# A change to a kernel

A Trainium2 kernel in raw Bass. Each change is traced through the code before it is run; then its result is given, and at the end why.

## The inputs

From the reference program:

~~~python
kernel_name = 'mk_xattn_ffn_d1_seqx_r8_2634f3'
~~~

The reference program's inputs, by name, type and shape:

~~~text
x: float32 [32, 56, 256]
ctx_2048: float32 [32, 1500, 256]
mask_BxS2_bf1: bool [32, 1500]
L0_xattn_Wq: float32 [256, 256]
L0_xattn_Wk: float32 [256, 64]
L0_xattn_Wv: float32 [256, 64]
L0_xattn_Wo: float32 [256, 256]
L0_ffn_gate_w: float32 [256, 32]
L0_ffn_wg: float32 [32, 256, 96]
L0_ffn_wu: float32 [32, 256, 96]
L0_ffn_wd: float32 [32, 96, 256]
L0_ffn_sg: float32 [256, 192]
L0_ffn_su: float32 [256, 192]
L0_ffn_sd: float32 [192, 256]
~~~

## The kernel

This version passes the check below. Parts that the changes do not touch are left out, as marked.

~~~python
from contextlib import ExitStack
import numpy as np
import concourse.bass as bass
from concourse import mybir
F32 = mybir.dt.float32
BF16 = mybir.dt.bfloat16
U8 = mybir.dt.uint8
F32R = mybir.dt.float32r
ALU = mybir.AluOpType
ACT = mybir.ActivationFunctionType
AX_X = mybir.AxisListType.X
B, NQ, D = 32, 56, 256
NK = 1500
G, J, DH = 4, 4, 16
H = G * J
T = B * NQ
NT = T // 128
BLK = 448
NBLK = T // BLK
TM = BLK // 4
NM = T // TM
E, TOPK, FE, FS = 32, 6, 96, 192
HID = E * FE + FS
NH = -(-HID // 128)
HP = NH * 128
EPS = 1e-5
THIRD = [(0, 512), (512, 512), (1024, NK - 1024)]
CHUNK = [(c, min(128, NK - c)) for c in range(0, NK, 128)]
NC = len(CHUNK)
QH = H * NQ
TQ = 2 * NQ
NU = 3 * 2 * G
def batch_order():
    cost = {"st": 36, "pv": 41, "kv": 64, "vt": 22, "last": 41, "mx": 15, "qb": 0, "o": 0, "cx": 0}
    work = []
    for c in range(NC):
        if c == NC - 1:
            work.append(("mx",))
        work.append(("st", c))
        if c == 0:
            work += [("last",), ("o", 0), ("vt", 2)]
        if c in (2, 3, 4):
            work.append(("o", c - 1))
        if c == 5:
            work.append(("qb",))
        if c in KV_STEPS:
            work.append(("kv", KV_STEPS.index(c), 0))
        if c:
            work.append(("pv", c - 1))
        if c in KV_STEPS:
            work.append(("kv", KV_STEPS.index(c), 1))
        if c - 1 in KV_STEPS:
            work.append(("cx", KV_STEPS.index(c - 1)))
        if c in (4, 8):
            work.append(("vt", c // 4 - 1))
    last = sum(cost[w[0]] for w in work) - UNITS_END
    order, done, n = [], 0, 0
    for w in work:
        order.append(w)
        done += cost[w[0]]
        burst = 0
        while n < NU and burst < UNITS_BURST and done >= UNITS_BEGIN + (last - UNITS_BEGIN) * n / (NU - 1):
            order.append(("u", n))
            n += 1
            burst += 1
    assert n == NU
    return order
UNITS_BEGIN, UNITS_END, UNITS_BURST = 80, 330, 2
KV_STEPS = (2, 6, 10)
ORDER = batch_order()
QBANDS = [0, 0, 0, 1, 1, 2]
NBAND = len(QBANDS)
BANDS = NBAND * DH
EXTRA = BANDS
MASKROW = EXTRA + 12
ROWS = MASKROW + 1
MASKED = -2.0 ** 100
PARTS = [(0, 0), (0, 1), (1, 0)]
VSTEPS = [1, 2, 4]
UP = list(range(16, 32)) * 2
CREDIT = 2
def _dram_in(nc, name, shape, dt):
    return nc.dram_tensor(name, shape, dt, kind="ExternalInput").ap()
def build(nc, x_nat, x_tr, ctx_tr, mask, w_q, w_kv, w_o, gate_w, w_moe, c_ident, c_identb, c_krows,
          c_qrows, c_sel, out_tr):
    ctx = ExitStack()
    with ctx:
        def sb(name, shape, dt, scope=ctx):
            return scope.enter_context(nc.sbuf_tensor(name, shape, dt))
        def sem(name):
            return ctx.enter_context(nc.semaphore(name))
        ident = sb("ident", [128, 128], F32)
        identb = sb("identb", [128, 128], BF16)
        wq = sb("wq", [128, 2, D], F32)
        wkv = sb("wkv", [128, 2, 128], F32)
        wo = sb("wo", [128, J, D], F32)
        gate = sb("gate", [128, 2, E], F32)
        attn_scope = ExitStack()
        attn = sb("attn", [128, J, T], F32, attn_scope)
        attn_scope.close()
        x2parts = sb("x2parts", [128, 4, T], F32R)
        x2p = [x2parts[:, 0:2, :], x2parts[:, 2:4, :]]
        stats = sb("stats", [128, NM, 6], F32)
        mv = sb("mv", [128, NM, 2], F32)
        var = sb("var", [128, NM], F32)
        std = sb("std", [128, NM], F32)
        rstd = sb("rstd", [128, NM], F32)
        newt = sb("newt", [128, NM], F32)
        warm = sb("warm", [1, 2], F32)
        att = ExitStack()
        qst = sb("qst", [ROWS, H, T], BF16, att)
        kvin = [sb(f"kvin{p}", [128, 2, NK], F32, att) for p in range(2)]
        kst0 = sb("kst0", [ROWS, G, NK], BF16, att)
        cxp = [[sb(f"cxp{p}{a}", [128, 2, 512], F32R, att) for a in range(2)] for p in range(2)]
        wkvp = [sb(f"wkvp{a}", [128, 2, 128], F32R, att) for a in range(2)]
        early = ExitStack()
        qparts0 = sb("qparts0", [128, 3, T], BF16, early)
        early.close()
        kst = [kst0, sb("kst1", [ROWS, G, NK], BF16, att)]
        kvf = [sb(f"kvf{p}", [128, 512], F32, att) for p in range(2)]
        kparts = [sb(f"kparts{p}", [64, 3, 512], BF16, att) for p in range(2)]
        kres = sb("kres", [64, 512], F32, att)
        vaug = [sb(f"vaug{p}", [128, NC, G, 32], F32, att) for p in range(2)]
        probs = [sb(f"probs{p}", [128, QH], F32, att) for p in range(2)]
        qs = [sb(f"qs{p}", [ROWS, QH], BF16, att) for p in range(2)]
        qb = [sb(f"qb{p}", [ROWS, QH], BF16, att) for p in range(2)]
        zero = sb("zero", [ROWS, 1], BF16, att)
        maxp = sb("maxp", [TQ, 2 * G, 3], F32, att)
        nmax = sb("nmax", [TQ, 2 * G], F32, att)
        nres = sb("nres", [TQ, 2 * G], F32, att)
        nparts = sb("nparts", [TQ, 2 * G, 3], BF16, att)
        maskin = probs[0][:, :].bitcast(U8)[0:B, 0:NK]
        maskb = probs[1][:, :].bitcast(BF16)[0:B, 0:NK]
        qf = [sb(f"qf{p}", [128, BLK], F32, att) for p in range(2)]
        qres = sb("qres", [128, BLK], F32, att)
        ssum, srec = (qf[p][:, 0:224] for p in range(2))
        attn_flat = attn[:, :, :].rearrange("p j t -> p (j t)")
        xnat = attn_flat[:, 0:NT * D].rearrange("p (n d) -> p n d", d=D)
        xnT = attn_flat[:, NT * D:NT * D + 2 * T].rearrange("p (h t) -> p h t", h=2)
        qparts = [qparts0[:, :, :],
                  attn_flat[:, 0:3 * T // 2].bitcast(BF16).rearrange("p (n t) -> p n t", n=3)]
        att.close()
        wmoe = sb("wmoe", [128, NH, 6, 128], F32)
        assert NH * 6 * 128 * 4 <= H * T * 2 + 2 * 2 * NK * 4
        resid = sb("resid", [128, 2, T], F32)
        assert NH * 6 * 128 * 4 + 2 * T * 4 <= H * T * 2 + 2 * 2 * NK * 4 + G * NK * 2 + 2 * 512 * 4
        x1nat = sb("x1nat", [TM, NM, D], F32)
        x2T = [sb(f"x2T{p}", [128, 2, BLK], F32) for p in range(2)]
# ... lines 149 to 165 left out
        stp = [ctx.enter_context(nc.psum_tensor(f"stp{p}", [128, 2, 512], F32)) for p in range(2)]
        sbk = [ctx.enter_context(nc.psum_tensor(f"sbk{p}", [128, 512], F32)) for p in range(2)]
        obk = ctx.enter_context(nc.psum_tensor("obk", [128, 512], F32))
        misc = ctx.enter_context(nc.psum_tensor("misc", [128, 512], F32))
        sbkb = sbk[0][:, :].bitcast(BF16)
        qbank = [stp[0][:, 0, :], stp[0][:, 1, :], stp[1][:, 0, :], stp[1][:, 1, :]]
        k_parts = nc.dram_tensor("k_parts", (2, 3, DH * G, NK), BF16, kind="Internal").ap()
        q_parts = nc.dram_tensor("q_parts", (2, 128, 3, T), BF16, kind="Internal").ap()
        mask_bias = nc.dram_tensor("mask_bias", (B, NK), BF16, kind="Internal").ap()
# ... lines 175 to 196 left out
        wkv_cut = [sem("wkv_high"), sem("wkv_low")]
        cx_cut = [sem("cx_high"), sem("cx_low")]
        kv_ready = sem("kv_ready")
        kv_out = sem("kv_out")
# ... lines 201 to 206 left out
        max_done = sem("max_done")
        nmax_step = sem("nmax_step")
        nmaxT_ready = sem("nmaxT_ready")
        qs_done = sem("qs_done")
        qb_done = sem("qb_done")
        qmax_done = sem("qmax_done")
        st_ready = sem("st_ready")
        exp_done = sem("exp_done")
        pv_ready = sem("pv_ready")
        o_done = sem("o_done")
        norm_step = sem("norm_step")
        y_ready = sem("y_ready")
        res_done = sem("res_done")
        x1t_ready = sem("x1t_ready")
        x1_done = sem("x1_done")
        x2n_done = sem("x2n_done")
        x2t_ready = sem("x2t_ready")
        x2_high = sem("x2_high")
        x2T_done = sem("x2T_done")
        x2_cut = sem("x2_cut")
        lg_ready = sem("lg_ready")
        score_done = sem("score_done")
        chosen_done = sem("chosen_done")
        cp_step = sem("cp_step")
        ct_ready = sem("ct_ready")
        ct_done = sem("ct_done")
        sel_in = sem("sel_in")
        NWP = 4
        WP = [(n * NH // NWP, (n + 1) * NH // NWP) for n in range(NWP)]
        w_in = [sem(f"w_in{n}") for n in range(NWP)]
        gu_ready = sem("gu_ready")
        gu_cut = [sem("gu_high"), sem("gu_low")]
        d_cut = [sem("d_high"), sem("d_low")]
        silu_done = sem("silu_done")
        hid_step = sem("hid_step")
        down_done = sem("down_done")
        out_done = sem("out_done")
        out_sent = sem("out_sent")
        block = ctx.enter_context(nc.Block())
        def first_batch(part):
            part(-2, -1, 0, kv=True)
        def over_batches(eng, part):
            part(-1, -1, 1, kv=True, turn=True)
            part(-1, -1, 1, nxt=True)
            part(0, 0, 0, now=True, nxt=True, turn=True, kv=True)
            part(1, 0, 1, now=True, nxt=True, turn=True, kv=True, end=True)
            with eng.Fori(1, B // 2 - 1) as i:
                for p in range(2):
                    part(2 * i + p, i, p, now=True, nxt=True, turn=True, kv=True, end=True)
            part(B - 2, B // 2 - 1, 0, now=True, nxt=True, turn=True, end=True)
            part(B - 1, B // 2 - 1, 1, now=True, end=True)
            part(B, B // 2, 0, end=True)
        def included(now, nxt, turn, kv, end):
            has = {"st": now, "pv": now, "u": nxt, "qb": nxt, "mx": nxt, "kv": kv, "cx": kv, "last": end, "o": end}
            return [w for w in ORDER if (turn if w == ("vt", 2) else kv if w[0] == "vt" else has[w[0]])]
        def turned_shares(t):
            bank = [stp[1][:, 1, :], stp[0][:, 0, :], sbk[0][:, :], sbk[1][:, :]][t]
            return bank.bitcast(BF16)[0:3 * E, 0:BLK]
        def wait_weights(eng, k):
            for n, (a, _) in enumerate(WP):
                if k == a:
                    eng.wait_ge(w_in[n], 16)
        def after(b, i, p, t):
            n = (t + 1) % 3
            k0, ks = THIRD[n]
            if n:
                return 3 * (b + 2) + n, kvin[p][:, :, k0:k0 + ks], cxp[(p + n) % 2], ks, None
            q = (p + 1) % 2
            return 3 * (b + 3), kvin[q][:, :, k0:k0 + ks], cxp[q], ks, (kvin_in[q], 16 * (i + 2 + p))
        @block.sync
        def _(sync):
            def load_kvin(p):
                sync.dma_start(kvin[p][:, :, :], ctx_tr[p].rearrange("(h p) k -> p h k", p=128)) \
                    .then_inc(kvin_in[p], 16)
            sync.dma_start(maskin, mask).then_inc(mask_in, 16)
            sync.dma_start(xnat, x_nat.rearrange("(n p) d -> p n d", p=128)).then_inc(x_in, 16)
            sync.dma_start(ident[:, :], c_ident).then_inc(wkv_in, 16)
            sync.dma_start(wkv[:, :, :], w_kv.rearrange("(h p) n -> p h n", p=128)).then_inc(wkv_in, 16)
            load_kvin(0)
            sync.dma_start(wq[:, :, :], w_q.rearrange("(h p) n -> p h n", p=128)).then_inc(wq_in, 16)
            sync.dma_start(kst[0][EXTRA:MASKROW, :, :], c_krows).then_inc(rows_in, 16)
            load_kvin(1)
            sync.dma_start(qst[EXTRA:ROWS, :, :], c_qrows).then_inc(rows_in, 16)
            for dst, src in [(identb[:, :], c_identb), (wo[:, :, :], w_o),
                             (gate[:, :, :], gate_w.rearrange("(h p) n -> p h n", p=128))]:
                sync.dma_start(dst, src).then_inc(small_in, 16)
            sync.wait_ge(mask_cut, 1)
            sync.dma_start(mask_bias, maskb).then_inc(mask_out, 16)
            sync.wait_ge(mask_out, 16)
            def part(b, i, p, now=False, nxt=False, turn=False, kv=False, end=False):
                if now and kv:
                    load_ctx(b + 3, (p + 3) % 2)
                for t in range(3 if kv else 0):
                    k0, ks = THIRD[t]
                    k = 3 * (b + 2) + t
                    sync.wait_ge(k_cut, 3 * k + 3)
                    for a, z in [(0, 1), (1, 3)]:
                        if now and a == 1:
                            sync.wait_ge(st_ready, NC * b + 4 * t + 4)
                        sync.dma_start(k_parts[p, a:z, :, k0:k0 + ks].rearrange("n r k -> r n k"),
                                       kparts[(p + t) % 2][:, a:z, 0:ks]).then_inc(kw_done, 16)
                    sync.wait_ge(kw_done, 32 * (k + 1))
                    for band, m in [(0, 3), (3, 2), (5, 1)]:
                        sync.dma_start(kst[p][band * DH:(band + m) * DH, :, k0:k0 + ks],
                                       k_parts[p, 0:m, :, k0:k0 + ks].rearrange("n (d g) k -> (n d) g k", g=G)) \
                            .then_inc(kst_in[p][t], 16)
                    sync.dma_start(kst[p][MASKROW:ROWS, :, k0:k0 + ks],
                                   row(mask_bias, b + 2)[:, k0:k0 + ks].unsqueeze(1).to_broadcast([1, G, ks])) \
                        .then_inc(kst_in[p][t], 16)
                if kv and turn and not now:
                    load_ctx(b + 3, (p + 3) % 2)
            def row(a, r):
                return a[bass.ds(r, 1), :]
            def load_ctx(r, n):
                sync.wait_ge(cx_cut[1], 3 * (r - 1))
                src = ctx_tr[bass.ds(r, 1)].rearrange("o (h p) k -> p (o h) k", p=128)
                sync.dma_start(kvin[n][:, :, :], src).then_inc(kvin_in[n], 16)
            first_batch(part)
            for m in range(2):
                sync.wait_ge(q_cut, 3 * NBLK * (m + 1))
                sync.dma_start(q_parts[m], qparts[m]).then_inc(qw_done, 16)
            sync.wait_ge(qw_done, 32)
            sync.dma_start(kst[1][EXTRA:MASKROW, :, :], c_krows).then_inc(rows_in, 16)
            for m in range(2):
                for band, n in enumerate(QBANDS):
                    sync.dma_start(qst[band * DH:band * DH + DH, m * 8:m * 8 + 8, :],
                                   q_parts[m, :, n].rearrange("(d h) t -> d h t", h=8)).then_inc(qst_in, 16)
            over_batches(sync, part)
            sync.wait_ge(qs_done, B)
            sync.wait_ge(cx_cut[1], 3 * B + 1)
            sync.wait_ge(kvin_in[0], 16 * (B // 2 + 1))
            sync.wait_ge(kvin_in[1], 16 * (B // 2))
            for n, (a, z) in enumerate(WP):
                sync.dma_start(wmoe[:, a:z], w_moe[:, a:z]).then_inc(w_in[n], 16)
            sync.wait_ge(kv_ready, 3 * B)
            sync.wait_ge(st_ready, NC * (B - 1))
            sync.wait_ge(cx_cut[1], 3 * B + 1)
            sync.dma_start(resid[:, :, :], x_tr.rearrange("(h p) t -> p h t", p=128)).then_inc(resid_in, 16)
            sync.wait_ge(norm_step, 4 * B)
            sync.dma_start(sel[:, :], c_sel).then_inc(sel_in, 16)
            with sync.Fori(0, NBLK) as t:
                sync.wait_ge(out_done, t + 1)
                sync.dma_start(out_tr.rearrange("(h p) t -> p h t", p=128)[:, :, bass.ds(t * BLK, BLK)],
                               resid[:, :, bass.ds(t * BLK, BLK)]).then_inc(out_sent, 16)
            sync.wait_ge(out_sent, 16 * NBLK)
        @block.tensor
        def _(pe):
            def turn(src, n, banks, ready, before, base):
                pe.wait_ge(before, base + 2 * n + 2)
                if n >= 2:
                    pe.wait_ge(xt_done, base // 2 + n - 1)
                for a in range(2):
                    for h in range(2):
                        mm = pe.transpose(banks[n % 2][:, h * 256 + a * 128:h * 256 + a * 128 + 128],
                                          src[:, 2 * n + a, h * 128:h * 128 + 128], ident[:, :])
                mm.then_inc(ready, 1)
            def scores(b, p, c):
                k0, ks = CHUNK[c]
                if c == 0:
                    pe.wait_ge(qmax_done, b + 1)
                pe.wait_ge(exp_done, NC * b + c - 1 + CREDIT)
                for g in range(G):
                    mm = pe.matmul(stp[c % 2][0:ks, g // 2, (g % 2) * 224:(g % 2) * 224 + 224],
                                   kst[p][:, g, k0:k0 + ks], qb[p][:, g * 224:g * 224 + 224], start=True, stop=True)
                mm.then_inc(st_ready, 1)
            def values(b, p, c):
                ks = CHUNK[c][1]
                if c == 0:
                    pe.wait_ge(o_done, b + 1)
                if c % 4 == 0:
                    pe.wait_ge(v_done, 4 * b + VSTEPS[c // 4])
                pe.wait_ge(exp_done, NC * b + c + 1 + CREDIT)
                for g in range(G):
                    mm = pe.matmul(obk[32 * g:32 * g + 32, 0:224], vaug[p][0:ks, c, g, :],
                                   probs[c % 2][0:ks, g * 224:g * 224 + 224], start=(c == 0), stop=(c == NC - 1))
                if c == NC - 1:
                    mm.then_inc(pv_ready, 1)
            def unit(b, i, n, u):
                t, q = divmod(u, 2 * G)
                k0, ks = THIRD[t]
                if q == 0:
                    pe.wait_ge(kst_in[n][t], 64 * (i + 1))
                if u == 0:
                    pe.wait_ge(qs_done, b + 1)
                if u >= 2 or not isinstance(b, int) or b > 0:
                    pe.wait_ge(max_done, NU * b + u - 1)
                pe.matmul(sbk[u % 2][0:TQ, 0:ks], qs[n][:, q * TQ:q * TQ + TQ],
                          kst[n][:, q // 2, k0:k0 + ks], start=True, stop=True).then_inc(s_ready, 1)
            def project(b, p, t, h):
                k0, ks = THIRD[t]
                if h == 0:
                    if not isinstance(b, int) or b or t:
                        pe.wait_ge(v_done, 4 * b + (VSTEPS[t - 1] if t else 0))
                    pe.wait_ge(cx_cut[1], 3 * b + t + 1)
                for n, (a, z) in enumerate(PARTS):
                    mm = pe.matmul(misc[:, 0:ks], wkvp[a][:, h, :], cxp[(p + t) % 2][z][:, h, 0:ks],
                                   start=(h == 0 and n == 0), stop=(h == 1 and n == 2))
                if h == 1:
                    mm.then_inc(kv_ready, 1)
            def turn_v(b, p, t):
                pe.wait_ge(kv_out, 2 * (3 * b + t) + 2)
                for a in range(4):
                    ks = CHUNK[4 * t + a][1]
                    mm = pe.transpose(misc[0:ks, a * 128:a * 128 + 128],
                                      kvf[(p + t) % 2][:, a * 128:a * 128 + ks], ident[:, :])
                mm.then_inc(vt_ready, 1)
            def turn_max(b):
                pe.wait_ge(nmax_step, 5 * (b + 1))
                for q in range(2 * G):
                    mm = pe.transpose(sbkb[EXTRA:EXTRA + 3, q * TQ:q * TQ + TQ], nparts[:, q, :],
                                      identb[0:TQ, 0:TQ])
                mm.then_inc(nmaxT_ready, 1)
            def part(b, i, p, now=False, nxt=False, turn=False, kv=False, end=False):
                for w in included(now, nxt, turn, kv, end):
                    if w[0] == "st":
                        scores(b, p, w[1])
                    elif w[0] == "pv":
                        values(b, p, w[1])
                    elif w[0] == "u":
                        unit(b + 1, i + p, (p + 1) % 2, w[1])
                    elif w[0] == "kv":
                        project(b + 2, p, w[1], w[2])
                    elif w[0] == "vt" and w[1] == 2:
                        turn_v(b + 1, (p + 1) % 2, 2)
                    elif w[0] == "vt":
                        turn_v(b + 2, p, w[1])
                    elif w[0] == "mx":
                        turn_max(b + 1)
                    elif w[0] == "last":
                        values(b - 1, (p + 1) % 2, NC - 1)
# ... lines 437 to 439 left out
            for n in range(NT // 2):
                turn(xnat, n, sbk, xt_ready, xn_done, 0)
            pe.wait_ge(xt_done, NT // 2)
            pe.wait_ge(wq_in, 16)
# ... lines 444 to 455 left out
            def project_out(t):
                for h in range(2):
                    if t:
                        pe.wait_ge(res_done, 2 * t - 1 + h)
                    for j in range(J):
                        mm = pe.matmul(stp[0][:, h, 0:BLK], wo[:, j, h * 128:h * 128 + 128],
                                       attn[:, j, t * BLK:t * BLK + BLK], start=(j == 0), stop=(j == J - 1))
                    mm.then_inc(y_ready, 1)
            def turn_x1(t):
                pe.wait_ge(res_done, 2 * (t + 1))
                if t:
                    pe.wait_ge(x1_done, 2 * t)
                for a in range(4):
                    for h in range(2):
                        c0 = t * BLK + a * TM
                        mm = pe.transpose(sbk[a // 2][0:TM, a % 2 * 256 + h * 128:a % 2 * 256 + h * 128 + 128],
                                          resid[:, h, c0:c0 + TM], ident[:, :])
                mm.then_inc(x1t_ready, 1)
            def turn_x2(t):
                pe.wait_ge(x2n_done, 4 * (t + 1))
                if t:
                    pe.wait_ge(x2T_done, 2 * t)
                for a in range(4):
                    for h in range(2):
                        mm = pe.transpose([obk, misc][h][:, a * TM:a * TM + TM],
                                          x1nat[:, 4 * t + a, h * 128:h * 128 + 128], ident[0:TM, 0:TM])
                mm.then_inc(x2t_ready, 1)
            def route(t):
                pe.wait_ge(x2T_done, 2 * (t + 1))
                for a in range(4):
                    for h in range(2):
                        n = 4 * t + a
                        mm = pe.matmul(stp[1][0:TM, 0, n * E:n * E + E], x2T[t % 2][:, h, a * TM:a * TM + TM],
                                       gate[:, h, :], start=(h == 0), stop=(h == 1))
                mm.then_inc(lg_ready, 1)
            def turn_shares(t):
                pe.wait_ge(cp_step, 5 * (t + 1))
                for a in range(4):
                    mm = pe.transpose(turned_shares(t)[:, a * TM:a * TM + TM], cparts[:, 4 * t + a, :],
                                      identb[0:TM, 0:TM])
                mm.then_inc(ct_ready, 1)
# ... lines 497 to 521 left out
            def down(s, k):
                pe.wait_ge(hid_step, 4 * s + 4)
                pe.wait_ge(d_cut[1], s + 1)
                for h in range(2):
                    for n, (a, z) in enumerate(PARTS):
                        mm = pe.matmul([obk, misc][h][:, 0:BLK], wdp[k % 2][a][:, h, :], hidp[k % 2][z][:, :],
                                       start=(k == 0 and n == 0), stop=(k == NH - 1 and n == 2))
                mm.then_inc(down_done, 1)
            def tiles(t, first):
                for k in range(NH):
                    s = NH * t + k
                    if not (first and k < 2):
                        pe.wait_ge(hid_step, 4 * (s - 2) + 2)
                    pe.wait_ge(gu_cut[1], s + 1)
                    for o in range(2):
                        for h in range(2):
                            for n, (a, z) in enumerate(PARTS):
                                pe.matmul(stp[k % 2][:, o, 0:BLK], wgup[k % 2][a][:, 2 * o + h, :],
                                          x2p[z][:, h, bass.ds(t * BLK, BLK)],
                                          start=(h == 0 and n == 0), stop=(h == 1 and n == 2))
                    pe.matmul(sbk[k % 2][:, 0:BLK], sel[:, k * 128:k * 128 + 128], combine[:, bass.ds(t * BLK, BLK)],
                              start=True, stop=True).then_inc(gu_ready, 1)
                    if k == 2 and not first:
                        pe.wait_ge(out_done, t)
                    if not (first and k < 2):
                        down(s - 2, (k - 2) % NH)
            tiles(0, True)
# ... lines 549 to 553 left out
        def _(act):
# ... lines 555 to 559 left out
            def take_v(b, p, t):
                act.wait_ge(vt_ready, 3 * b + t + 1)
                for a, z, ks in ([(0, 4, 128)] if t < 2 else [(0, 3, 128), (3, 4, CHUNK[-1][1])]):
                    nc.scalar.copy(vaug[p][0:ks, 4 * t + a:4 * t + z, :, 0:DH],
                                          misc[0:ks, :].rearrange("k (c w g d) -> k c w g d", w=2, g=G, d=DH)
                                          [:, a:z, 1]).then_inc(v_done, 1)
            def part(b, i, p, now=False, nxt=False, turn=False, kv=False, end=False):
                for w in included(now, nxt, turn, kv, end):
                    if w[0] == "st":
                        c = w[1]
                        ks = CHUNK[c][1]
                        act.wait_ge(st_ready, NC * b + c + 1)
                        nc.scalar.activation(probs[c % 2][0:ks, :].rearrange("k (a n) -> k a n", a=2),
                                             stp[c % 2][0:ks, :, 0:448], ACT.Exp).then_inc(exp_done, 1)
                    elif w[0] == "vt" and w[1] == 2:
                        take_v(b + 1, (p + 1) % 2, 2)
                    elif w[0] == "vt":
                        take_v(b + 2, p, w[1])
                    elif w[0] == "kv" and w[2] == 1:
                        t = w[1]
                        k = 3 * (b + 2) + t
                        n = (p + t) % 2
                        ts = THIRD[t][1]
                        act.wait_ge(kv_ready, k + 1)
                        if not isinstance(k, int) or k >= 2:
                            act.wait_ge(vt_ready, k - 1)
                            act.wait_ge(k_cut, 3 * (k - 1))
                            act.wait_ge(kw_done, 32 * (k - 1))
                        nc.scalar.copy(kparts[n][:, 0, 0:ts], misc[0:64, 0:ts]).then_inc(kv_out, 1)
                        nc.scalar.copy(kvf[n][:, 0:ts], misc[:, 0:ts]).then_inc(kv_out, 1)
                    elif w[0] == "cx":
                        k, src, dst, ks, load = after(b, i, p, w[1])
                        if load:
                            act.wait_ge(*load)
                        if not isinstance(k, int) or k >= 2:
                            act.wait_ge(kv_ready, k - 1)
                        nc.scalar.copy(dst[0][:, :, 0:ks], src).then_inc(cx_cut[0], 1)
            act.wait_ge(wkv_in, 32)
            nc.scalar.copy(wkvp[0][:, :, :], wkv[:, :, :]).then_inc(wkv_cut[0], 1)
            act.wait_ge(kvin_in[0], 16)
            nc.scalar.copy(cxp[0][0][:, :, :], kvin[0][:, :, 0:512]).then_inc(cx_cut[0], 1)
            act.wait_ge(ones_set, 4)
            first_batch(part)
            for n in range(NT // 2):
                act.wait_ge(xt_ready, n + 1)
                nc.scalar.copy(xnT[:, :, n * 256:n * 256 + 256],
                               sbk[n % 2][:, :].rearrange("p (h t) -> p h t", h=2)).then_inc(xt_done, 1)
            for k in range(2 * NBLK):
                m, t = divmod(k, NBLK)
                act.wait_ge(q_ready, k + 1)
                nc.scalar.mul(qparts[m][:, 0, t * BLK:t * BLK + BLK], qbank[t][:, 0:BLK], DH ** -0.5) \
                    .then_inc(q_out, 1)
                if k >= 2:
                    act.wait_ge(q_cut, 3 * (k - 1))
                nc.scalar.mul(qf[k % 2][:, :], qbank[t][:, 0:BLK], DH ** -0.5).then_inc(q_out, 1)
            over_batches(act, part)
            def take_x1(t):
                act.wait_ge(x1t_ready, t + 1)
                for a in range(2):
                    nc.scalar.copy(x1nat[:, 4 * t + 2 * a:4 * t + 2 * a + 2, :],
                                   sbk[a][0:TM, :].rearrange("p (a d) -> p a d", a=2)).then_inc(x1_done, 1)
            def root(t):
                c = slice(4 * t, 4 * t + 4)
                act.wait_ge(var_done, t + 2)
                nc.scalar.activation(std[0:TM, c], var[0:TM, c], ACT.Sqrt).then_inc(std_done, 1)
            def take_x2(t):
                act.wait_ge(x2t_ready, t + 1)
                if t >= 2:
                    act.wait_ge(lg_ready, t - 1)
                    act.wait_ge(x2_cut, t - 1)
                for h in range(2):
                    nc.scalar.copy(x2T[t % 2][:, h, :], [obk, misc][h][:, 0:BLK]).then_inc(x2T_done, 1)
                act.wait_ge(x2T_done, 2 * (t + 1))
                for h in range(2):
                    nc.scalar.copy(x2p[0][:, h, t * BLK:t * BLK + BLK], x2T[t % 2][:, h, :]).then_inc(x2_high, 1)
            def take_scores(t, z):
                act.wait_ge(lg_ready, z)
                nc.scalar.activation(score[:, 4 * t:4 * z, 0:E],
                                     stp[1][0:TM, 0, 4 * t * E:4 * z * E].rearrange("p (n e) -> p n e", e=E),
                                     ACT.Sigmoid).then_inc(score_done, 1)
            def take_shares(t):
                act.wait_ge(ct_ready, t + 1)
                nc.scalar.copy(combine[0:3 * E, t * BLK:t * BLK + BLK], turned_shares(t)).then_inc(ct_done, 1)
            def cut_gu(k):
                nc.scalar.copy(wgup[k % 2][0][:, :, :], wmoe[:, k, 0:4, :]).then_inc(gu_cut[0], 1)
            def cut_d(k):
                nc.scalar.copy(wdp[k % 2][0][:, :, :], wmoe[:, k, 4:6, :]).then_inc(d_cut[0], 1)
            take_x1(0)
            root(0)
            take_x1(1)
            root(1)
            take_x2(0)
            take_x1(2)
            root(2)
            take_x2(1)
            take_x1(3)
            root(3)
            wait_weights(act, 0)
            cut_gu(0)
            cut_gu(1)
            take_x2(2)
            take_scores(0, NBLK - 1)
            take_x2(3)
            take_scores(NBLK - 1, NBLK)
            for t in range(NBLK):
                take_shares(t)
            def tiles(t, first):
                for k in range(NH):
                    act.wait_ge(gu_ready, NH * t + k + 1)
                    nc.scalar.activation(silu[k % 2][:, :], stp[k % 2][:, 0, 0:BLK], ACT.Silu).then_inc(silu_done, 1)
                    if first:
                        wait_weights(act, k + 2)
                    cut_gu((k + 2) % NH)
                    if not (first and k == 0):
                        cut_d((k - 1) % NH)
            tiles(0, True)
            with act.Fori(1, NBLK) as t:
                tiles(t, False)
            act.wait_ge(down_done, NH * NBLK - 2)
            cut_d(NH - 1)
        @block.gpsimd
        def _(pool):
            nc.gpsimd.memset(warm[:, :], 0.0).then_inc(ones_set, 1)
            nc.gpsimd.memset(zero[:, :], 0.0).then_inc(ones_set, 1)
            for n in range(2):
                nc.gpsimd.memset(vaug[n][:, :, :, DH:32], 1.0).then_inc(ones_set, 1)
            def take_q(b, p):
                nc.gpsimd.tensor_tensor(qs[p][:, :].rearrange("r (h q) -> r h q", h=H), qst[:, :, bass.ds(b * NQ, NQ)],
                                        zero[:, :].unsqueeze(2).to_broadcast([ROWS, H, NQ]), ALU.add) \
                    .then_inc(qs_done, 1)
            def part(b, i, p, now=False, nxt=False, turn=False, kv=False, end=False):
                for t in range(3 if kv else 0):
                    k = 3 * (b + 2) + t
                    n = (p + t) % 2
                    ts = THIRD[t][1]
                    pool.wait_ge(kv_out, 2 * k + 2)
                    if not (isinstance(k, int) and k == 0):
                        pool.wait_ge(k_cut, 3 * k)
                    nc.gpsimd.tensor_tensor(kres[:, 0:ts], kvf[n][0:64, 0:ts], kparts[n][:, 0, 0:ts],
                                            ALU.subtract).then_inc(k_cut, 1)
                    nc.gpsimd.tensor_tensor(kparts[n][:, 1, 0:ts], kvf[n][0:64, 0:ts], kparts[n][:, 0, 0:ts],
                                            ALU.subtract).then_inc(k_cut, 1)
                    pool.wait_ge(k_cut, 3 * k + 2)
                    nc.gpsimd.tensor_tensor(kparts[n][:, 2, 0:ts], kres[:, 0:ts], kparts[n][:, 1, 0:ts],
                                            ALU.subtract).then_inc(k_cut, 1)
                    k, src, dst, ks, _ = after(b, i, p, t)
                    pool.wait_ge(cx_cut[0], k + 1)
                    nc.gpsimd.tensor_tensor(dst[1][:, :, 0:ks], src, dst[0][:, :, 0:ks], ALU.subtract) \
                        .then_inc(cx_cut[1], 1)
                    if now and t == 1:
                        pool.wait_ge(st_ready, NC * b + 1)
                        pool.wait_ge(qb_done, b + 1)
                        take_q(b + 2, p)
                if nxt and not now:
                    pool.wait_ge(ones_set, 4)
                    pool.wait_ge(rows_in, 48)
                    pool.wait_ge(qst_in, 16 * 2 * NBAND)
                    take_q(0, 0)
                    take_q(1, 1)
            pool.wait_ge(wkv_cut[0], 1)
            nc.gpsimd.tensor_tensor(wkvp[1][:, :, :], wkv[:, :, :], wkvp[0][:, :, :], ALU.subtract) \
                .then_inc(wkv_cut[1], 1)
            pool.wait_ge(cx_cut[0], 1)
            nc.gpsimd.tensor_tensor(cxp[0][1][:, :, :], kvin[0][:, :, 0:512], cxp[0][0][:, :, :], ALU.subtract) \
                .then_inc(cx_cut[1], 1)
            first_batch(part)
            over_batches(pool, part)
            def cut_x2(t):
                c = slice(t * BLK, t * BLK + BLK)
                pool.wait_ge(x2_high, 2 * (t + 1))
                nc.gpsimd.tensor_tensor(x2p[1][:, :, c], x2T[t % 2][:, :, :], x2p[0][:, :, c], ALU.subtract) \
                    .then_inc(x2_cut, 1)
            def cut_shares(t):
                n = slice(4 * t, 4 * t + 4)
                w = wrec[:, n].unsqueeze(2).to_broadcast([TM, 4, E])
                pool.wait_ge(chosen_done, t + 1)
                nc.gpsimd.tensor_tensor(share[:, n], chosen[:, n], w, ALU.mult).then_inc(cp_step, 1)
                pool.wait_ge(cp_step, 5 * t + 1)
                nc.gpsimd.tensor_copy(cparts[:, n, 0:E], share[:, n]).then_inc(cp_step, 1)
                pool.wait_ge(cp_step, 5 * t + 2)
                nc.gpsimd.tensor_tensor(cres[:, n], share[:, n], cparts[:, n, 0:E], ALU.subtract).then_inc(cp_step, 1)
                pool.wait_ge(cp_step, 5 * t + 3)
                nc.gpsimd.tensor_copy(cparts[:, n, E:2 * E], cres[:, n]).then_inc(cp_step, 1)
                pool.wait_ge(cp_step, 5 * t + 4)
                nc.gpsimd.tensor_tensor(cparts[:, n, 2 * E:3 * E], cres[:, n], cparts[:, n, E:2 * E], ALU.subtract) \
                    .then_inc(cp_step, 1)
            def cut_gu(s, k):
                pool.wait_ge(gu_cut[0], s + 1)
                nc.gpsimd.tensor_tensor(wgup[k % 2][1][:, :, :], wmoe[:, k, 0:4, :], wgup[k % 2][0][:, :, :],
                                        ALU.subtract).then_inc(gu_cut[1], 1)
            def cut_d(s, k):
                pool.wait_ge(d_cut[0], s + 1)
                nc.gpsimd.tensor_tensor(wdp[k % 2][1][:, :, :], wmoe[:, k, 4:6, :], wdp[k % 2][0][:, :, :],
                                        ALU.subtract).then_inc(d_cut[1], 1)
            cut_x2(0)
            cut_x2(1)
            wait_weights(pool, 0)
            cut_gu(0, 0)
            cut_gu(1, 1)
            cut_x2(2)
            cut_shares(0)
            cut_x2(3)
            for t in range(1, NBLK):
                cut_shares(t)
            def tiles(t, first):
                for k in range(NH):
                    s = NH * t + k
                    if first:
                        wait_weights(pool, k + 2)
                    cut_gu(s + 2, (k + 2) % NH)
                    if not (first and k == 0):
                        cut_d(s - 1, (k - 1) % NH)
            tiles(0, True)
            with pool.Fori(1, NBLK) as t:
                tiles(t, False)
            cut_d(NH * NBLK - 1, NH - 1)
        @block.vector
        def _(dve):
            step = [0]
            def own(ins):
                ins.then_inc(vec, 1)
                step[0] += 1
                return step[0]
            dve.wait_ge(mask_in, 16)
            nc.vector.tensor_scalar(maskb, maskin, -1.0, -MASKED, ALU.add, ALU.mult) \
                .then_inc(mask_cut, 1)
            def layer_norm(x, rows, tiles, turn, done):
                c = slice(tiles[0], tiles[-1] + 1)
                r = slice(0, rows)
                for n in tiles:
                    last = own(nc.vector.bn_stats(stats[r, n, :], x[:, n, :]))
                dve.wait_ge(vec, last)
                for n in tiles:
                    last = own(nc.vector.bn_aggr(mv[r, n, :], stats[r, n, :]))
                dve.wait_ge(vec, last)
                nc.vector.tensor_scalar(var[r, c], mv[r, c, 1], EPS, None, ALU.add).then_inc(var_done, 1)
                dve.wait_ge(std_done, turn)
                dve.wait_ge(vec, own(nc.vector.reciprocal(rstd[r, c], std[r, c])))
                dve.wait_ge(vec, own(nc.vector.tensor_tensor(newt[r, c], rstd[r, c], rstd[r, c], ALU.mult)))
                dve.wait_ge(vec, own(nc.vector.tensor_tensor(newt[r, c], newt[r, c], var[r, c], ALU.mult)))
                dve.wait_ge(vec, own(nc.vector.tensor_scalar(newt[r, c], newt[r, c], -0.5, 1.5, ALU.mult, ALU.add)))
                dve.wait_ge(vec, own(nc.vector.tensor_tensor(rstd[r, c], rstd[r, c], newt[r, c], ALU.mult)))
                for n in tiles:
                    nc.vector.tensor_scalar(x[:, n, :], x[:, n, :], mv[r, n, 0:1], rstd[r, n:n + 1],
                                            ALU.subtract, ALU.mult).then_inc(done, 1)
            dve.wait_ge(x_in, 16)
            layer_norm(xnat, 128, range(NT), 1, xn_done)
            for k in range(2 * NBLK):
                m, t = divmod(k, NBLK)
                q = qparts[m][:, :, t * BLK:t * BLK + BLK]
                dve.wait_ge(q_out, 2 * (k + 1))
                nc.vector.tensor_tensor(qres[:, :], qf[k % 2][:, :], q[:, 0], ALU.subtract).then_inc(q_cut, 1)
                dve.wait_ge(q_cut, 3 * k + 1)
                nc.vector.tensor_copy(q[:, 1], qres[:, :]).then_inc(q_cut, 1)
                dve.wait_ge(q_cut, 3 * k + 2)
                nc.vector.tensor_tensor(q[:, 2], qres[:, :], q[:, 1], ALU.subtract).then_inc(q_cut, 1)
                dve.wait_ge(q_cut, 3 * k + 3)
            nc.vector.memset(nmax[:, :], 0.0).then_inc(o_done, 1)
            dve.wait_ge(o_done, 1)
            def minus_max(b, p):
# ... lines 820 to 824 left out
                dve.wait_ge(nmax_step, 5 * b + 2)
                nc.vector.tensor_tensor(nres[:, :], nmax[:, :], nparts[:, :, 0], ALU.subtract) \
                    .then_inc(nmax_step, 1)
                dve.wait_ge(nmax_step, 5 * b + 3)
                nc.vector.tensor_copy(nparts[:, :, 1], nres[:, :]).then_inc(nmax_step, 1)
                dve.wait_ge(nmax_step, 5 * b + 4)
                nc.vector.tensor_tensor(nparts[:, :, 2], nres[:, :], nparts[:, :, 1], ALU.subtract) \
                    .then_inc(nmax_step, 1)
                dve.wait_ge(nmaxT_ready, b + 1)
# ... lines 834 to 836 left out
            def finish(b, n):
# ... lines 838 to 847 left out
                else:
                    o = attn[:, :, bass.ds(b * NQ, NQ)]
                    dve.wait_ge(norm_step, 4 * b + 3)
                    nc.vector.tensor_tensor(o, o, srec.rearrange("p (j q) -> p j q", j=J), ALU.mult) \
                        .then_inc(norm_step, 1)
            def part(b, i, p, now=False, nxt=False, turn=False, kv=False, end=False):
                bn = b + 1
                for w in included(now, nxt, turn, kv, end):
                    if w[0] == "u":
                        t, q = divmod(w[1], 2 * G)
                        dve.wait_ge(s_ready, NU * bn + w[1] + 1)
                        nc.vector.tensor_reduce(maxp[:, q, t:t + 1], sbk[w[1] % 2][0:TQ, 0:THIRD[t][1]], AX_X,
                                                ALU.max).then_inc(max_done, 1)
                    elif w[0] == "qb":
                        dve.wait_ge(qs_done, bn + 1)
                        if now:
                            dve.wait_ge(st_ready, NC * b + 1)
                        nc.vector.tensor_copy(qb[(p + 1) % 2][:, :], qs[(p + 1) % 2][:, :]).then_inc(qb_done, 1)
                    elif w[0] == "mx":
                        minus_max(bn, (p + 1) % 2)
                    elif w[0] == "o":
                        finish(b - 1, w[1])
# ... lines 870 to 873 left out
            def add_attention(t):
                for h in range(2):
                    dve.wait_ge(y_ready, 2 * t + h + 1)
                    r = resid[:, h, t * BLK:t * BLK + BLK]
                    nc.vector.tensor_tensor(r, r, stp[0][:, h, 0:BLK], ALU.add).then_inc(res_done, 1)
            def norm(t):
                dve.wait_ge(x1_done, 2 * (t + 1))
                layer_norm(x1nat, TM, range(4 * t, 4 * t + 4), t + 2, x2n_done)
# ... lines 882 to 908 left out
            def output(t):
                dve.wait_ge(down_done, NH * (t + 1))
                for h in range(2):
                    r = resid[:, h, bass.ds(t * BLK, BLK)]
                    ins = nc.vector.tensor_tensor(r, r, [obk, misc][h][:, 0:BLK], ALU.add)
                    if h == 0:
                        ins.then_inc(vec, 1)
                ins.then_inc(out_done, 1)
            def tiles(t, first):
                for k in range(NH):
# ... lines 919 to 923 left out
                    nc.vector.tensor_tensor(hid[:, :], gated[:, :], sbk[k % 2][:, 0:BLK], ALU.mult) \
                        .then_inc(hid_step, 1)
                    if not (first and k < 2):
                        dve.wait_ge(down_done, s - 1)
                    dve.wait_ge(hid_step, 4 * s + 2)
                    nc.vector.tensor_copy(hidp[k % 2][0][:, :], hid[:, :]).then_inc(hid_step, 1)
                    dve.wait_ge(hid_step, 4 * s + 3)
                    nc.vector.tensor_tensor(hidp[k % 2][1][:, :], hid[:, :], hidp[k % 2][0][:, :],
                                            ALU.subtract).then_inc(hid_step, 1)
                    if k == 1 and not first:
                        output(t - 1)
            tiles(0, True)
# ... lines 936 to 939 left out
def _bf16_parts(a):
    a = np.asarray(a, np.float64)
    parts = []
    for _ in range(3):
        h = a.astype(NP_BF16)
        parts.append(h)
        a = a - h.astype(np.float64)
    return parts
# ... lines 948 to 971 left out
def kernel(x, ctx_2048, mask_BxS2_bf1, L0_xattn_Wq, L0_xattn_Wk, L0_xattn_Wv, L0_xattn_Wo, L0_ffn_gate_w,
# ... lines 973 to 975 left out
    def f(a):
        return np.asarray(a)
    def wide(routed, shared):
        a = np.concatenate([f(routed).transpose(1, 0, 2).reshape(D, E * FE), f(shared)], 1)
        return np.pad(a, ((0, 0), (0, HP - HID)))
# ... lines 981 to 1002 left out
    out = nc.dram_tensor("out_tr", (D, T), F32, kind="ExternalOutput").ap()
# ... lines 1004 to 1007 left out
~~~

## The check

Each version is built for the chip and then run in the instruction-level simulator with its race detector on. The run must end, and the outputs must be finite and agree with the reference within bounds. A version can fail by a data race, a semaphore race, a deadlock, NaN or inf, wrong values, a read of memory that it has not written, or a refusal by the build. The simulator fills memory that was never written with NaN and refuses most reads of bytes that still belong to an earlier tile.

## Change 1, to the kernel above

~~~diff
--- before.py
+++ after.py
@@ -49,8 +49,8 @@
             work.append(("pv", c - 1))
         if c in KV_STEPS:
             work.append(("kv", KV_STEPS.index(c), 1))
-        if c - 1 in KV_STEPS:
-            work.append(("cx", KV_STEPS.index(c - 1)))
+        if c + 1 in KV_STEPS:
+            work.append(("cx", KV_STEPS.index(c + 1)))
         if c in (4, 8):
             work.append(("vt", c // 4 - 1))
     last = sum(cost[w[0]] for w in work) - UNITS_END
@@ -689,6 +689,10 @@
                     .then_inc(qs_done, 1)
             def part(b, i, p, now=False, nxt=False, turn=False, kv=False, end=False):
                 for t in range(3 if kv else 0):
+                    k, src, dst, ks, _ = after(b, i, p, t)
+                    pool.wait_ge(cx_cut[0], k + 1)
+                    nc.gpsimd.tensor_tensor(dst[1][:, :, 0:ks], src, dst[0][:, :, 0:ks], ALU.subtract) \
+                        .then_inc(cx_cut[1], 1)
                     k = 3 * (b + 2) + t
                     n = (p + t) % 2
                     ts = THIRD[t][1]
@@ -702,10 +706,6 @@
                     pool.wait_ge(k_cut, 3 * k + 2)
                     nc.gpsimd.tensor_tensor(kparts[n][:, 2, 0:ts], kres[:, 0:ts], kparts[n][:, 1, 0:ts],
                                             ALU.subtract).then_inc(k_cut, 1)
-                    k, src, dst, ks, _ = after(b, i, p, t)
-                    pool.wait_ge(cx_cut[0], k + 1)
-                    nc.gpsimd.tensor_tensor(dst[1][:, :, 0:ks], src, dst[0][:, :, 0:ks], ALU.subtract) \
-                        .then_inc(cx_cut[1], 1)
                     if now and t == 1:
                         pool.wait_ge(st_ready, NC * b + 1)
                         pool.wait_ge(qb_done, b + 1)
~~~

### Trace

1. The diff, hunk by hunk.
 - Hunk 1, `batch_order`: `("cx", j)` moves from c = 3, 7, 11 to c = 1, 5, 9, ahead of `("kv", j, 0)` at c = 2, 6, 10. ACT alone acts on "cx": it reads `kvin`, writes `cxp[..][0]`, increments `cx_cut[0]`, and waits on `kvin_in` and `kv_ready`.
 - Hunks 2 and 3, Pool `part`: the low-part subtract (`cxp[..][1]`, wait on `cx_cut[0]`, increment of `cx_cut[1]`) moves from after the three k cuts of step t to before them. `k` is then reassigned to `3 * (b + 2) + t`, so the k cuts keep their index.

2. Does the earlier ACT copy overwrite a `cxp` slot still being read? `after` gives piece 3(b+2)+t+1 for t = 0, 1, in slot `(p + n) % 2`. The projection of step t reads slot `(p + t) % 2`, the other one. ACT keeps `act.wait_ge(kv_ready, k - 1)`. For piece 2, `kv_ready` >= 1 means piece 0, the previous user of slot 0, has been projected. That projection itself waited on `cx_cut[1]` >= 1, so Pool had also finished reading the old high part. Pool's write of the low part follows ACT through `cx_cut[0]`. No overlap here.

3. First call, `part(-2, -1, 0, kv=True)`.
 - ACT: cx 0 is piece 1, with no `kv_ready` wait. Then kv 0 copies. cx 1 is piece 2, with `kv_ready` >= 1. cx 2 is piece 3, with `kvin_in[1]` >= 16·(-1+2+0) = 16, which `load_kvin(1)` supplies at the start.
 - Pool: low cut of piece 1 needs `cx_cut[0]` >= 2, then the k cuts of piece 0, and so on in the same order as ACT.
 - PE: projections need `cx_cut[1]` >= 1, 2, 3; all are supplied.
 This call runs to its end.

4. Next call with kv, `part(-1, -1, 1, kv=True, turn=True)`. On ACT, cx 0 and cx 1 cut pieces 4 and 5 of batch 1 from `kvin[1]`, already loaded. cx 2 calls `after(-1, -1, 1, 2)`: n = 0, q = 0, k = 6, and load `(kvin_in[0], 16 * (i + 2 + p))` = 16·2 = 32. So ACT stops at `act.wait_ge(*load)` for 32. `load_kvin(0)` gave the first 16; who gives the second?

5. The second comes from `load_ctx(2, 0)`. In sync's `part(-1)` `now` is false, so the first `load_ctx` is skipped; the one at the end, `if kv and turn and not now: load_ctx(b + 3, (p + 3) % 2)`, comes after the loop over t = 0..2. That loop's last trip has k = 3·1+2 = 5 and executes `sync.wait_ge(k_cut, 3 * k + 3)` = 18.

6. Who raises `k_cut` to 18? Pool, with the three k cuts of piece 5 at t = 2. Before them Pool now runs the moved block: `pool.wait_ge(cx_cut[0], k + 1)` with k = 6, so 7. That seventh increment is the ACT copy held in step 4. The k cuts also need `kv_out` >= 12, from ACT's copies at `("kv", 2, 1)`, c = 10, which ACT reaches only after cx 2 at c = 9.

7. The cycle is therefore: ACT waits for `kvin_in[0]` = 32; sync issues that load only after `k_cut` = 18; Pool reaches 18 only after ACT's cx 2 and ACT's kv 2 copies. PE can project piece 5 (`cx_cut[1]` >= 6 is met), but that feeds only ACT. In the old order the kv copies and k cuts of piece 5 came first, so sync could reach its load before ACT needed it. Both hunks close the cycle independently.

8. Later batches, briefly: with `now` true the load stands ahead of sync's loop, waiting for `cx_cut[1]` >= 3(b+2), already met by the previous call. The trouble is confined to the second batch, which every run must cross.

9. Remaining: no operand, shape or engine changes, and the sizes are unchanged. `kvin[0]` holds batch 0 until `cx_cut[1]` >= 3, so no early overwrite arises. Lines of `_constants`, `minus_max`, `choose`, `finish`, `tiles` and `kernel` left out touch none of these waits in the printed text.

10. Weighing: no race was found before this point, and the cycle among ACT, sync and Pool holds on every schedule. The forecast is a hang while the second batch is being prepared, before any output is written.

Verdict before the run: it deadlocks (chance of passing: 2 in 100).

### Result

The version deadlocked.

~~~text
DeadlockException: Deadlock detected!
simulate(): machine quiescent with 34 timeline(s) still parked — deadlock:
  core 0 I-126: parked on SemWait { wait: SyncWait { sync_type: semaphore, id: 129, ant_name: Some("k_cut"), wait_mode: sem_ge_imm, wait_value: Some(18), wait_reg: None }, receive_overhead_ns: 0 }
  core 0 I-3800: parked on SemWait { wait: SyncWait { sync_type: semaphore, id: 121, ant_name: Some("kvin_in0"), wait_mode: sem_ge_imm, wait_value: Some(32), wait_reg: None }, receive_overhead_ns: 4 }
  core 0 I-4598: parked on SemWait { wait: SyncWait { sync_type: semaphore, id: 125, ant_name: Some("cx_high"), wait_mode: sem_ge_imm, wait_value: Some(7), wait_reg: None }, receive_overhead_ns: 35 }
  core 0 I-5272: parked on SemWait { wait: SyncWait { sync_type: semaphore, id: 139, ant_name: Some("s_ready"), wait_mode: sem_ge_imm, wait_value: Some(1), wait_reg: None }, receive_overhead_ns: 7 }
[cut]
~~~

## Trying a fix

Trace steps 4 to 7 found this cycle: sync is parked on `k_cut` 18, ACT on `kvin_in0` 32 and Pool on `cx_high` 7. The printed `s_ready` 1 is DVE downstream; the message is cut. Batch 2's load must precede sync's loop in `part(-1)`.

~~~diff
--- before.py
+++ after.py
@@ -295,5 +295,5 @@
             sync.wait_ge(mask_out, 16)
             def part(b, i, p, now=False, nxt=False, turn=False, kv=False, end=False):
-                if now and kv:
+                if kv and turn:
                     load_ctx(b + 3, (p + 3) % 2)
                 for t in range(3 if kv else 0):
@@ -314,6 +314,4 @@
                                    row(mask_bias, b + 2)[:, k0:k0 + ks].unsqueeze(1).to_broadcast([1, G, ks])) \
                         .then_inc(kst_in[p][t], 16)
-                if kv and turn and not now:
-                    load_ctx(b + 3, (p + 3) % 2)
             def row(a, r):
                 return a[bass.ds(r, 1), :]
~~~

`load_ctx(2, 0)` then needs only `cx_cut[1]` 3, raised by Pool in the first call after all three cuts of `kvin[0]`, so nothing still reads the buffer. Its increment follows ACT's wait for 16. Later calls with `kv` all have `turn` true, so their loads and the total count are unchanged. The risk is a steady-state cycle that the first hid; the counts traced per batch show none. Chance of passing: 91 in 100.

The patched version passed the check.

The pass confirms that the earlier load ends the ring with both early cuts kept (it was not run on a chip). The patch cures the fault and gives up no part of the change. "Batch 2's load must precede sync's loop" is too strong: it need only precede the `k_cut` wait of the last trip, so a place inside the loop, just before that wait, would do.

## Why change 1 failed

The rule comes from the code: a wait that only one later increment can meet hangs when that increment's source stands behind another wait of the same ring. Before the change, ACT's kv copies and Pool's k cuts of piece 5 came ahead of the work that needed the load, so sync could finish its loop and issue it. A chip would hang as well (not run); the Trainium skill's page on debugging hangs lists unsatisfiable semaphore waits as a cause.

The trace in hindsight. The forecast of a hang was right, and steps 4 to 7 decided it.

Recounted: `cx_cut[0]` has 1 + 3 + 2 = 6 increments before the held copy, one short of what Pool waits for. With k = 5, `k_cut` is 3·5 + 3 = 18 and `kv_out` is 2·5 + 2 = 12. Step 7's claim that either hunk alone closes the ring also holds by the code, though neither was run alone.

The ring rests on no left-out line. The result settles the hang. Step 2's slot argument and step 8's confinement of the trouble to the second batch are supported by the pass of the patched version, which keeps the early cuts. No second fault showed.

To carry over. When prefetch work is moved earlier on one queue, check in every call, the first ones included, the place where its load is issued on another queue, and whether that issue stands behind a wait whose source the moved work now precedes.
